# A change to a kernel

A Trainium2 kernel in raw Bass. Each change is traced through the code before it is run; then its result is given, and at the end why.

## The inputs

From the reference program:

~~~python
kernel_name = 'mk_gnn_resnorm_d1_gnn_r8_827ac8'
_drawn_inputs = setup_inputs
def setup_inputs(seed: int=0):
    np.random.seed(seed)
    _w = jnp.asarray
    def _rec_inputs():
        import jax
        import jax.numpy as jnp
        _gk = jax.random.key(seed)
        x = -0.000202 + 1 * jax.random.normal(jax.random.fold_in(_gk, 1), (12500, 64), jnp.float32)
        src = jax.random.randint(jax.random.fold_in(_gk, 2), (200000,), 0, 12500, jnp.int32)
        dst = jnp.minimum((12500 * jax.random.uniform(jax.random.fold_in(_gk, 3), (200000,)) ** 2.0).astype(jnp.int32), 99999)
        _o = jnp.argsort(dst, stable=True)
        src = src[_o]
        dst = dst[_o]
        edge_attr_41 = -0.000138925 + 0.999911 * jax.random.normal(jax.random.fold_in(_gk, 12), (200000, 41), jnp.float32)
        return (x, src, dst, edge_attr_41)
    x, src, dst, edge_attr_41 = _rec_inputs()
    def _L0_gnn_setup():
        import jax, jax.numpy as jnp
        import numpy as np
        N_NODES = 12500
        N_EDGES = 150000
        NODE_F = 64
        EDGE_F = 41
        EPS = 1e-05
        def _bn(x, gamma, beta):
            m = x.mean(axis=0)
            v = x.var(axis=0)
            return gamma * (x - m) * jax.lax.rsqrt(v + EPS) + beta
        key = jax.random.key(seed)
        ks = jax.random.split(key, 12)
        cat = 2 * NODE_F + EDGE_F
        return {'node_feats': jax.random.normal(ks[0], (N_NODES, NODE_F), dtype=jnp.float32), 'edge_feats': jax.random.normal(ks[1], (N_EDGES, EDGE_F), dtype=jnp.float32), 'src': jax.random.randint(ks[2], (N_EDGES,), 0, N_NODES, dtype=jnp.int32), 'dst': jax.random.randint(ks[3], (N_EDGES,), 0, N_NODES, dtype=jnp.int32), 'W1': jax.random.normal(ks[4], (NODE_F, cat), dtype=jnp.float32) / np.sqrt(cat), 'b1': jnp.zeros((NODE_F,), dtype=jnp.float32), 'W2': jax.random.normal(ks[5], (NODE_F, cat), dtype=jnp.float32) / np.sqrt(cat), 'b2': jnp.zeros((NODE_F,), dtype=jnp.float32), 'g1': jnp.ones((NODE_F,), dtype=jnp.float32), 'bt1': jnp.zeros((NODE_F,), dtype=jnp.float32), 'g2': jnp.ones((NODE_F,), dtype=jnp.float32), 'bt2': jnp.zeros((NODE_F,), dtype=jnp.float32), 'g3': jnp.ones((NODE_F,), dtype=jnp.float32), 'bt3': jnp.zeros((NODE_F,), dtype=jnp.float32)}
    _L0_gnn_all = _L0_gnn_setup()
    _L0_gnn_in = {k: v for k, v in _L0_gnn_all.items() if k in ('W1', 'b1', 'W2', 'b2', 'g1', 'bt1', 'g2', 'bt2', 'g3', 'bt3')}
    del _L0_gnn_all
    return {'x': x, 'src': src, 'dst': dst, 'edge_attr_41': edge_attr_41, 'L0_gnn_W1': _L0_gnn_in['W1'], 'L0_gnn_b1': _L0_gnn_in['b1'], 'L0_gnn_W2': _L0_gnn_in['W2'], 'L0_gnn_b2': _L0_gnn_in['b2'], 'L0_gnn_g1': _L0_gnn_in['g1'], 'L0_gnn_bt1': _L0_gnn_in['bt1'], 'L0_gnn_g2': _L0_gnn_in['g2'], 'L0_gnn_bt2': _L0_gnn_in['bt2'], 'L0_gnn_g3': _L0_gnn_in['g3'], 'L0_gnn_bt3': _L0_gnn_in['bt3']}
def setup_inputs(seed=0):
    import zlib
    import numpy as np
    out = dict(_drawn_inputs(seed))
    spreads = {'L0_gnn_b1': (0.0, 2.0),
     'L0_gnn_b2': (0.0, 0.1),
     'L0_gnn_g1': (1.0, 0.6),
     'L0_gnn_bt1': (0.0, 0.8),
     'L0_gnn_g2': (1.0, 0.6),
     'L0_gnn_bt2': (0.0, 2.0),
     'L0_gnn_g3': (1.0, 0.2),
     'L0_gnn_bt3': (0.0, 0.1)}
    factors = {}
    for name, (base, spread) in spreads.items():
        noise = np.random.default_rng([zlib.crc32(name.encode()), seed]).standard_normal(out[name].shape)
        drawn = base * np.exp(spread * noise) if base else spread * noise
        out[name] = jnp.asarray(drawn.astype(out[name].dtype))
    for name, factor in factors.items():
        out[name] = (out[name] * factor).astype(out[name].dtype)
    return out
~~~

## The kernel

This version passes the check below. Parts that the changes do not touch are left out, as marked.

~~~python
import numpy as np
import concourse.bass as bass
from concourse import mybir
from contextlib import ExitStack
F32 = mybir.dt.float32
I32 = mybir.dt.int32
ALU = mybir.AluOpType
ACT = mybir.ActivationFunctionType
AX = mybir.AxisListType
N_NODES, N_EDGES, F, EDGE_F = 12500, 200000, 64, 41
EPS = 1e-5
P = 128
HALF = 512
TILES = HALF // P
GROUPS = N_EDGES // (2 * HALF)
CHUNK = 3
CHUNKS = GROUPS // CHUNK
T_HALF = (N_EDGES - GROUPS * 2 * HALF) // 2
T_P = 80
T_TILES = T_HALF // T_P
HALVES = 2 * GROUPS + 2
# ... lines 22 to 24 left out
N_PAD = NODE_TILES * P
WIN = 84
# ... lines 27 to 38 left out
        self.half, self.tile, self.tiles = half, tile, half // tile
FULL, RAGGED = Halves(HALF, P), Halves(T_HALF, T_P)
def after(eng, sem, count):
    if isinstance(count, int) and count <= 0:
        return
    eng.wait_ge(sem, count)
def rounds(eng, total, slots, body):
    for s in range(slots):
        body(s, s, 0)
    turns = total // slots
    with eng.Fori(1, turns) as i:
        for s in range(slots):
            body(i * slots + s, s, i)
    for s in range(total - turns * slots):
        body(turns * slots + s, s, turns)
class Item:
    def __init__(self, c, slot, turn):
        self.c, self.slot, self.turn = c, slot, turn
        ragged = isinstance(c, int) and c == CHUNKS
        self.size, self.groups = (RAGGED, 1) if ragged else (FULL, CHUNK)
    def cols(self, buf):
        return buf[:] if self.size is FULL else buf[:, 0, 0:self.size.half]
def pipeline(eng, slots, lag, body):
    def step(t, s, turn):
        def back(k):
            c = t - k
            if isinstance(c, int) and not 0 <= c <= CHUNKS:
                return None
            return Item(c, (s - k) % slots, turn + (s - k) // slots)
        body(back)
# ... lines 69 to 76 left out
def build(nc, xt, x_nodes, src_t, src_r, dst_t, dst_r, dst_h, dst_hr, e_main,
          x, w_dst, w_src, w_edges, norms, out):
    ctx = ExitStack()
    with ctx:
        def dram(name, shape, dt=F32):
# ... lines 82 to 88 left out
        edge_mem = dram("edge_mem", [GROUPS, P, HALF])
        near_mem = dram("near_mem", [GROUPS, P, TILES * WIN])
        edge_mem_r = dram("edge_mem_r", [P, T_HALF])
        def keep(name, shape, dt=F32):
            return ctx.enter_context(nc.sbuf_tensor(name, shape, dt))
        def sem(name):
            return ctx.enter_context(nc.semaphore(name))
        def chunk_of(c):
            return edge_mem[bass.ds(c * CHUNK, CHUNK)].rearrange("k p w -> p k w")
        ident = keep("ident", [P, P])
        fold = keep("fold", [P, P])
        base_s = keep("base_s", [1, HALVES], I32)
        base_c = keep("base_c", [1, CHUNKS + 1, 8], I32)
        flag = keep("flag", [1, 1], I32)
        beyond = keep("beyond", [1, 1])
        flag3 = keep("flag3", [1, 1], I32)
        rel = keep("rel", [P, GROUPS, 2 * TILES])
        rel_r = keep("rel_r", [T_P, 2 * T_TILES])
        dst_tf = keep("dst_tf", [P, GROUPS, 2 * TILES])
        dst_rf = keep("dst_rf", [T_P, 2 * T_TILES])
        iota_row = keep("iota_row", [P, WIN])
        gb = keep("gb", [P, 6])
        bn1 = keep("bn1", [P, 2])
        bn2 = keep("bn2", [P, 2])
        bn3 = keep("bn3", [P, 2])
        tmp = keep("tmp", [P, 12])
        bumps = sem("bumps")
        agg = keep("agg", [P, N_PAD])
        C_SLOTS = 12
# ... lines 118 to 124 stand in the diff
            def sb(name, shape, dt=F32):
                return stage.enter_context(nc.sbuf_tensor(name, shape, dt))
            S = 4
            src_idx = sb("src_idx", [P, GROUPS, 2 * TILES], I32)
            src_idx_r = sb("src_idx_r", [T_P, 2 * T_TILES], I32)
            idx_pair = [sb(f"idx{s}", [P, 2, 2 * TILES], I32) for s in range(2)]
            idx = [idx_pair[s // 2][:, s % 2] for s in range(S)]
            rows = [sb(f"rows{s}", [P, TILES, 2, F]) for s in range(S)]
# ... lines 133 to 135 left out
            with_w = [sb(f"with_w{s}", [P, 2, F]) for s in range(S)]
            hot = [into_pair[s // 2][0:WIN, s % 2] for s in range(S)]
            e_in = [into_pair[s][WIN:WIN + E_ROWS] for s in range(2)]
            q_in = [with_w[s][0:Q_ROWS] for s in range(S)]
            d_in = sb("d_in", [WIN, 2, 2, HALF])
            near_pair = [sb(f"near_one{s}", [P, 2, TILES, WIN]) for s in range(2)]
# ... lines 142 to 148 left out
            stats = sb("stats", [P, GROUPS + 1, 6])
# ... lines 150 to 158 left out
            more = s_all[:, 4:7].rearrange("p s k w -> p (s k w)")
# ... lines 160 to 173 left out
            xg_ps = [stage.enter_context(nc.psum_tensor(f"xg_ps{s}", [P, HALF], F32)) for s in range(3)]
            node_ps = stage.enter_context(nc.psum_tensor("node_ps", [P, HALF], F32))
# ... lines 176 to 181 left out
            iota_ps = node_ps[:, HALVES:HALVES + WIN]
            tiles_in, tiles_cast, places_made, iota_set, near_made = (
                sem(n) for n in ("tiles_in", "tiles_cast", "places_made", "iota_set", "near_made"))
# ... lines 185 to 196 left out
            ahead = [sem(f"ahead{s}") for s in range(S)]
# ... lines 198 to 215 left out
            def _(sp):
# ... lines 217 to 229 left out
                for row, main, ragged in ((base_f, low[:, 0, :], low_r[:, 0, :]), (base_i, low_i[:], low_ri[:]),
                                          (reach, low[:, 2, :], low_r[:, 2, :])):
                    sp.dma_start(row[:, 0:2 * GROUPS].rearrange("a (p h) -> (a p) h", p=D_ROWS), main).then_inc(bases_out, 16)
                    sp.dma_start(row[:, 2 * GROUPS:].rearrange("a (p h) -> (a p) h", p=2), ragged).then_inc(bases_out, 16)
                sp.wait_ge(bases_out, 8 * 16)
                sp.dma_start(base_s[:], base_i).then_inc(bases_in, 16)
# ... lines 236 to 242 stand in the diff
                    sp.dma_start(early[n] if n < EARLY else s_in[n - EARLY], chunk_of(c)).then_inc(z_ahead, 16)
                def store_near(j, s):
                    sp.wait_ge(near_made, j + 1)
                    sp.dma_start(near_mem[bass.ds(j * 2, 2)].rearrange("k p w -> p k w"),
                                 near_pair[s][:].rearrange("p k t n -> p k (t n)")).then_inc(near_stored[s], 16)
                def spread_dst(j):
                    after(sp, hot_ready, j * 2)
                    if isinstance(j, int) and j == PAIRS_OF - 1:
                        sp.dma_start(d_in[:, 0], dst_f[:, j * 4 * HALF:MAIN].rearrange("a (h w) -> a h w", h=2).partition_broadcast(WIN)
                                     ).then_inc(d_loaded, 16)
                        sp.dma_start(d_in[:, 1, :, 0:T_HALF], dst_f[:, MAIN:].rearrange("a (h w) -> a h w", h=2).partition_broadcast(WIN)
                                     ).then_inc(d_loaded, 16)
                    else:
                        sp.dma_start(d_in[:].rearrange("p q h w -> p (q h w)"), dst_f[:, bass.ds(j * 4 * HALF, 4 * HALF)].partition_broadcast(WIN)
                                     ).then_inc(d_loaded, 16)
                def four_bases(i):
                    _, bases = nc.values_load_multi_w_load_instructions(
                        base_s[:, bass.ds(i * 2 * S, 2 * S)], engines=[mybir.EngineType.SP], min_val=0, max_val=N_PAD - WIN,
                        skip_runtime_bounds_check_because="the bases are clipped to this range where they are made")
                    return bases
                def load(j, s, bases, general):
# ... lines 264 to 272 left out
                    sp.dma_start(e_in[s], e_main[bass.ds(j, 1)].rearrange("a r q h w -> (a r) q h w")).then_inc(loaded[s], 16)
                    if not general:
                        for q in range(2):
                            sp.dma_start(q_in[2 * s + q][:, 0, :], q_table[bass.ds(bases[4 * s + 2 * q], Q_ROWS), :]).then_inc(q_low[2 * s + q], 16)
                    if general:
                        for q in range(2):
                            with sp.Fori(0, WINDOWS) as w:
                                sp.wait_ge(win_used, (j * 2 + q) * WINDOWS + w + 1)
                                sp.dma_start(qw_in[:], q_table[bass.ds(w * WIN, WIN), :]).then_inc(win_loaded, 16)
                def all_groups(general):
# ... lines 283 to 290 left out
                    else:
                        for j in range(PAIRS_OF):
                            if j % 2 == 0:
                                bases = four_bases(j // 2)
# ... lines 295 to 301 left out
                    sp.wait_ge(z_ahead, 16 * (EARLY + C_SLOTS))
# ... lines 303 to 311 left out
            def _(gp):
                def gather(j, g, s, size, table):
                    first = isinstance(g, int) and g < 2 * S
                    if s % 2 == 0 and not first:
                        gp.wait_ge(idx_ready, j - 3 + (isinstance(j, int) and j == PAIRS_OF - 1))
# ... lines 317 to 347 left out
            def _(pe):
                pe.wait_ge(w_in, 16)
                pe.wait_ge(w_in2, (4 + S) * 16)
                for n in range(BLOCKS):
                    pe.wait_ge(x_loaded[n], 16)
                    for i, part in enumerate(PARTS_OF_BLOCK):
                        after(pe, v_copied if i % 2 else p_copied, (n - 1) * 2 + i // 2 + 1)
                        for b in range(part.start, part.stop):
                            mm = pe.matmul(both_ps[i][:, b - part.start], x_in[n][:, b, :], w_both[:], start=True, stop=True)
# ... lines 357 to 361 left out
                def window(to, s, w, which, height, first, last):
                    for h in range(2):
                        mm = pe.matmul(to[h * F:(h + 1) * F, 0:w], which(h)[0:height], into_z[s][0:height, h, 0:w], start=first, stop=last)
                    return mm
                def group(g, s, turn, size, general):
# ... lines 367 to 398 left out
                    if isinstance(g, int) and g < S:
                        after(pe, xg_ready, g - 1)
                        for t in range(size.tiles):
                            mm = pe.transpose(xg_ps[s][:, t * size.tile:(t + 1) * size.tile], edges(t), eye)
                        mm.then_inc(turned, 1)
                        pe.wait_ge(xg_ready, g + 1)
                        mm = pe.matmul(to[:, 0:w], w_rows, xg[s % 2][:, 0:w], start=False, stop=True)
                    else:
                        after(pe, z_copied, g - S + 1)
                        for t in range(size.tiles):
                            mm = pe.transpose(xg_ps[s][:, t * size.tile:(t + 1) * size.tile], edges(t), eye)
# ... lines 410 to 450 left out
                def copy_rows(g, s, size):
                    act.wait_ge(turned, g + 1)
                    after(act, z_ready, g - 1)
                    act.activation(xg[s % 2][:, 0:size.half], xg_ps[s][:, 0:size.half], ACT.Copy).then_inc(xg_ready, 1)
# ... lines 455 to 506 left out
            def _(v):
# ... lines 508 to 560 left out
                def near_of(j, s, turn):
                    if isinstance(j, int) and j == PAIRS_OF - 1:
                        to, places, shape = near_pair[s][:, 0], rel[:, GROUPS - 1:GROUPS, 0:TILES], [P, TILES, WIN]
                        places = places.rearrange("p k (t a) -> p (k t) a", a=1)
                        row = iota_ps.rearrange("p (a n) -> p a n", a=1)
                    else:
                        to, places, shape = near_pair[s][:], rel[:, bass.ds(j * 2, 2), 0:TILES], [P, 2, TILES, WIN]
                        places = places.rearrange("p k (t a) -> p k t a", a=1)
                        row = iota_ps.rearrange("p (a b n) -> p a b n", a=1, b=1)
                    after(v, near_stored[s], 16 * turn)
                    v.tensor_tensor(to, row.broadcast_to(shape), places.broadcast_to(shape), ALU.is_equal).then_inc(near_made, 1)
                def make_hot(g, s, turn, size, general):
                    if s % 2 == 0:
                        v.wait_ge(d_loaded, 32 * turn + 16 * (s // 2) + (32 if isinstance(g, int) and g == GROUPS - 1 else 16))
                    if not general:
                        shape = [WIN, 2, size.half]
# ... lines 577 to 579 left out
                    else:
                        v.sem_inc(bumps, 1)
                        with v.Fori(0, WINDOWS) as k:
                            v.wait_ge(win_used, g * WINDOWS + k + 1)
                            for h in range(2):
                                hots = v.tensor_scalar(hot[s][:, h, 0:size.half], d_in[:, s % 2, h, 0:size.half],
                                                       win_col[0:WIN, bass.ds(k, 1)], None, ALU.is_equal)
                            hots.then_inc(win_hot, 1)
                        v.wait_ge(win_hot, g * WINDOWS + WINDOWS)
                        v.sem_inc(hot_ready, 1)
                def group(g, s, turn, size, general):
# ... lines 591 to 602 left out
                    else:
                        v.wait_ge(z_ready, g + 1)
                        v.tensor_tensor(z, z, xg_ps[s][:, part], ALU.add).then_inc(z_copied, 1)
                    v.wait_ge(z_copied, g + 1)
                    v.bn_stats(stats[:, bass.ds(g, 1), :].rearrange("p a k -> p (a k)"), z_sb[s][:, 0:size.half]).then_inc(z_counted, 1)
# ... lines 608 to 611 left out
                def all_groups(general):
# ... lines 613 to 621 left out
                    v.bn_aggr(tmp[:, 10:12], stats[:, 0:COUNTED, :]).then_inc(summed_up, 1)
                    v.wait_ge(summed_up, 1)
                    v.tensor_scalar(summary[:, 0:1], tmp[:, 10:11], 0.0, float(COUNTED * HALF), ALU.mult, ALU.add).then_inc(summed_up, 1)
# ... lines 625 to 640 left out
        stage = ExitStack()
        with stage:
            def sb(name, shape, dt=F32):
                return stage.enter_context(nc.sbuf_tensor(name, shape, dt))
            s_buf_r = sb("s_buf_r", [P, T_HALF])
            more_pair = [sb(f"more{n}", [P, 2 * CHUNK, HALF]) for n in range(MORE // 2)]
            more = [more_pair[n // 2][:, n % 2 * CHUNK:(n % 2 + 1) * CHUNK] for n in range(MORE)]
            more_loaded = [sem(f"more_loaded{n}") for n in range(MORE // 2)]
            more_kept = sem("more_kept")
            S, FIRST = C_SLOTS, EARLY + MORE
            stats = sb("stats2", [P, GROUPS + 1, 6])
            pair_ps = stage.enter_context(nc.psum_tensor("pair_ps", [P, 512], F32))
            z_loaded = [sem(f"z_loaded{s}") for s in range(S)]
            r_loaded, gated, s_counted, s_kept = sem("r_loaded"), sem("gated"), sem("s_counted"), sem("s_kept")
            aggr, paired, rooted, bn2_steps = sem("aggr2"), sem("paired2"), sem("rooted2"), sem("bn2_steps")
            high = sb("high", [P, 2])
            high_count = sb("high_count", [1, 1])
            ones_col = sb("ones_col", [P, 1])
# ... lines 659 to 682 stand in the diff
                    sp.wait_ge(gated, EARLY + 2 * n + 2)
                    sp.dma_start(chunk_pair(n), more_pair[n][:]).then_inc(more_kept, 16)
                sp.wait_ge(s_kept, 16 * EARLY)
                sp.wait_ge(more_kept, 16 * (MORE // 2))
            @blk.scalar
            def _(act):
                for n in range(EARLY):
                    act.activation(early[n], early[n], ACT.Sigmoid, scale=bn1[:, 0:1], bias=bn1[:, 1:2]).then_inc(gated, 1)
                for n in range(MORE):
                    if n % 2 == 0:
                        act.wait_ge(more_loaded[n // 2], 16)
                    act.activation(more[n], more[n], ACT.Sigmoid, scale=bn1[:, 0:1], bias=bn1[:, 1:2]).then_inc(gated, 1)
                def gate(n, c, s, turn):
                    after(act, z_loaded[s], 16 * turn)
                    act.activation(s_in[s], s_in[s], ACT.Sigmoid, scale=bn1[:, 0:1], bias=bn1[:, 1:2]).then_inc(gated, 1)
                in_order(act, gate)
                act.wait_ge(r_loaded, 16)
                act.activation(s_buf_r[:], s_buf_r[:], ACT.Sigmoid, scale=bn1[:, 0:1], bias=bn1[:, 1:2]).then_inc(gated, 1)
                act.wait_ge(aggr, 3)
                act.activation(tmp[:, 7:8], tmp[:, 6:7], ACT.Sqrt).then_inc(rooted, 1)
                act.preload_act_table_set("natural_log_exp_and_others")
# ... lines 704 to 709 stand in the diff
            @blk.vector
            def _(v):
# ... lines 712 to 728 stand in the diff
                v.bn_stats(stats[:, GROUPS, :], s_buf_r[:]).then_inc(s_counted, 1)
                norm_coefficients(v, stats[:], s_counted, CHUNKS + 1, gb[:, 2:3], gb[:, 3:4], bn2,
                                  tmp, pair_ps, aggr, paired, rooted, bn2_steps)
                v.tensor_tensor(high[:, 0:1], bn2[:, 0:1], bn2[:, 1:2], ALU.add).then_inc(high_steps, 1)
                v.wait_ge(high_steps, 1)
                v.tensor_tensor(high[:, 0:1], high[:, 0:1], bn2[:, 1:2], ALU.max).then_inc(high_steps, 1)
                v.wait_ge(high_steps, 2)
                v.tensor_scalar(high[:, 1:2], high[:, 0:1], PLAIN_MAX, None, ALU.is_ge).then_inc(high_set, 1)
                v.wait_ge(highs, 1)
                v.tensor_tensor(high_count[:], pair_ps[0:1, 2:3], beyond[:], ALU.add).then_inc(high_steps, 1)
                v.wait_ge(high_steps, 3)
# ... lines 740 to 747 stand in the diff
                pe.wait_ge(ones_set, 3)
                pe.wait_ge(high_set, 1)
                pe.matmul(pair_ps[0:1, 2:3], high[:, 1:2], ones_col[:], start=True, stop=True).then_inc(highs, 1)
        stage = ExitStack()
# ... lines 752 to 758 stand in the diff
            near_by_half = [near[s][:].rearrange("p (k h t) n -> p k h t n", k=CHUNK, h=2) for s in range(2)]
            near_w = near[0]
            lin = near[1][:].rearrange("p j n -> p (j n)")[:, 0:CHUNK * HALF].rearrange("p (k w) -> p k w", k=CHUNK)
# ... lines 762 to 795 stand in the diff
                    pipeline(eng, S, lag, lambda back: step(back, False))
                with eng.Else():
                    pipeline(eng, S, lag, lambda back: step(back, True))
                eng.nop()
            @blk.sync
            def _(sp):
                def step(back, general):
                    m = back(0)
                    if m and not here(m):
                        after(sp, h_ready, m.c - S + 1)
                        sp.dma_start(m.cols(s_in[m.slot]), chunk_of(m.c) if m.size is FULL else edge_mem_r).then_inc(z_loaded[m.slot], 16)
                    m = back(S)
                    if m and m.size is FULL and not general:
                        after(sp, summed, (m.c - 1) * CHUNK)
                        sp.dma_start(near_by_half[m.slot % 2][:, :, 0].rearrange("p k t n -> p k (t n)"),
                                     near_mem[bass.ds(m.c * CHUNK, CHUNK)].rearrange("k p w -> p k w")).then_inc(near_loaded[m.slot % 2], 16)
                by_path(sp, S, step)
            @blk.scalar
            def _(act):
# ... lines 815 to 846 stand in the diff
                def step(back, general):
                    if m := back(1):
                        gp.wait_ge(maxed if general else logged, m.c + 1)
                        gp.tensor_tensor(m.cols(h_buf[m.slot % H]), m.cols(h_buf[m.slot % H]), m.cols(s_in[m.slot]), ALU.mult).then_inc(h_ready, 1)
                by_path(gp, 1, step)
            @blk.tensor
            def _(pe):
                def window_sums(m, k, hots):
# ... lines 855 to 882 stand in the diff
                                with pe.Fori(0, WINDOWS) as w:
                                    pe.wait_ge(win_near, g * WINDOWS + w + 1)
                                    window_sums(m, k, near_w).then_inc(win_summed, 1)
                                pe.wait_ge(win_summed, (g + 1) * WINDOWS)
                                pe.sem_inc(summed, 1)
                by_path(pe, 3, step)
            @blk.vector
            def _(v):
# ... lines 891 to 897 stand in the diff
                def dst_of(m, table, table_r, k):
                    if m.size is RAGGED:
                        return table_r[:]
# ... lines 901 to 917 stand in the diff
                        v.wait_ge(summed, g + 1)
                        after(v, win_added, g)
                        add(m, k, 0, bases[2 * k])
                        add(m, k, 1, bases[2 * k + 1]).then_inc(win_added, 1)
                def bases_of(m):
                    row = base_c[:, m.c, 0:2 * m.groups]
                    _, bases = nc.values_load_multi_w_load_instructions(
                        row, engines=[mybir.EngineType.DVE], min_val=0, max_val=N_PAD - WIN,
# ... lines 926 to 949 stand in the diff
                        v.wait_ge(logged, m.c + 1)
                        v.wait_ge(lined, m.c + 1)
                        v.tensor_tensor(m.cols(h_buf[m.slot % H]), m.cols(h_buf[m.slot % H]), m.cols(lin), ALU.max).then_inc(maxed, 1)
                    copy_rows(back(2))
                    if m := back(3):
                        part = win_rel[0:m.size.tile, 0:2 * m.size.tiles]
                        for k in range(m.groups):
                            g = m.c * CHUNK + k
                            with v.Fori(0, WINDOWS) as w:
                                v.wait_ge(win_added, g * WINDOWS + w + 1)
                                v.tensor_scalar(part, dst_of(m, dst_tf, dst_rf, k), win_start[0:m.size.tile, bass.ds(w, 1)],
                                                None, ALU.subtract).then_inc(rel_made, 1)
                                v.wait_ge(rel_made, g * WINDOWS + w + 1)
                                equal(near_w[0:m.size.tile, 0:2 * m.size.tiles, :], part).then_inc(win_near, 1)
                                v.wait_ge(win_summed, g * WINDOWS + w + 1)
                                add(m, k, 0, w * WIN)
                                add(m, k, 1, w * WIN).then_inc(win_added, 1)
                    if m := back(0):
# ... lines 968 to 974 stand in the diff
                    all_plain()
                with v.Else():
                    v.sem_inc(win_added, 1)
                    pipeline(v, S, 3, step_general)
                v.nop()
        chunks.close()
        stage = ExitStack()
        with stage:
            def sb(name, shape, dt=F32):
                return stage.enter_context(nc.sbuf_tensor(name, shape, dt))
# ... lines 985 to 987 left out
            PARTS = [slice(c, min(c + COLS, N_HALF)) for c in range(0, N_HALF, COLS)]
            N = len(PARTS)
# ... lines 990 to 1003 left out
            stats = sb("stats3", [P, N, 6])
            shift = sb("shift", [P, 1])
            y_ps = [stage.enter_context(nc.psum_tensor(f"y_ps{s}", [P, 512], F32)) for s in range(S)]
# ... lines 1007 to 1012 left out
            centred, squared, averaged, logged, inverted, inv_squared, multiplied, divided, refined, stored = (
# ... lines 1014 to 1027 left out
            def _(gp):
                gp.memset(eps[:], EPS).then_inc(averages, 1)
                gp.memset(average[:], 0.0).then_inc(averages, 1)
                gp.wait_ge(averages, 2)
                for h in range(2):
                    lanes = slice(h * F, (h + 1) * F)
                    gp.memset(average[lanes, lanes], 1.0 / F).then_inc(averages, 1)
                gp.wait_ge(averages, 4)
                gp.tensor_tensor(centre[:], ident[:], average[:], ALU.subtract).then_inc(centres, 1)
                gp.wait_ge(centres, 1)
                gp.tensor_tensor(centre_x[:], centre[:], centre[:], ALU.add).then_inc(centres, 1)
                def finish(n):
                    if n % 2 == 1:
                        return
                    gp.wait_ge(divided, n + 1)
                    gp.wait_ge(refined, n + 1)
                    gp.tensor_tensor(y[:, PARTS[n]], y[:, PARTS[n]], refine[n % V][:, 0:width(n)], ALU.mult).then_inc(normed[0], 1)
                for n in range(N):
                    part = inv_dev[n % S][:, 0:width(n)]
                    gp.wait_ge(inverted, n + 1)
# ... lines 1048 to 1054 left out
            def _(pe):
                for n in range(N):
                    after(pe, f_counted, n - S + 1)
                    after(pe, f_copied, n - S + 1)
                    for h in range(2):
                        mm = pe.matmul(y_ps[n % S][h * F:(h + 1) * F, 0:width(n)], fold[:, 0:F],
# ... lines 1061 to 1147 left out
    def step(ins):
        n[0] += 1
        ins.then_inc(steps, 1)
        v.wait_ge(steps, n[0])
# ... lines 1152 to 1214 left out
~~~

## The check

Each version is built for the chip and then run in the instruction-level simulator with its race detector on. The run must end, and the outputs must be finite and agree with the reference within bounds. A version can fail by a data race, a semaphore race, a deadlock, NaN or inf, wrong values, a read of memory that it has not written, or a refusal by the build. The simulator fills memory that was never written with NaN and refuses most reads of bytes that still belong to an earlier tile.

## Change 1, to the kernel above

~~~diff
--- before.py
+++ after.py
@@ -118,7 +118,12 @@
         chunks = ctx.enter_context(ExitStack())
         s_all = chunks.enter_context(nc.sbuf_tensor("s_all", [P, C_SLOTS, CHUNK, HALF], F32))
         s_in = [s_all[:, s] for s in range(C_SLOTS)]
-        EARLY, MORE = 8, 8
+        READY_RUNS, GATE_RUNS = (range(18, 24), range(36, 42), range(54, 58)), (
+            range(12, 18), range(24, 30), range(30, 36), range(42, 48), range(48, 54), range(58, 64), range(64, CHUNKS + 1))
+        READY = [c for run in READY_RUNS for c in run]
+        GATED = [c for run in GATE_RUNS for c in run]
+        EARLY = 8
+        MORE = len(READY) - EARLY
         early = [agg[:, n * CHUNK * HALF:(n + 1) * CHUNK * HALF].rearrange("p (k w) -> p k w", k=CHUNK) for n in range(EARLY)]
         stage = ExitStack()
         with stage:
@@ -236,7 +241,7 @@
                 sp.dma_start(reach_row[:], reach).then_inc(bases_in, 16)
                 sp.dma_start(base_all[:], base_f.rearrange("a h -> (a h)").partition_broadcast(P)).then_inc(bases_in, 16)
                 def fetch_ahead(n):
-                    c = C_SLOTS + n + (MORE if n >= EARLY else 0)
+                    c = READY[n] if n < EARLY else GATED[n - EARLY]
                     last = ((c + 1) * CHUNK - 1) // 2
                     for s in range(2):
                         sp.wait_ge(z_stored[s], 16 * ((last - s) // 2 + 1))
@@ -659,24 +664,26 @@
             high_steps, high_set, highs = (sem(n) for n in ("high_steps", "high_set", "highs"))
             MAIN_CHUNKS = CHUNKS - S - FIRST
             def in_order(eng, body):
-                rounds(eng, MAIN_CHUNKS, S, lambda n, s, turn: body(n, n + S + FIRST, s, turn))
+                for n in range(MAIN_CHUNKS):
+                    body(n, GATED[n], n % S, n // S)
                 for n in range(MAIN_CHUNKS, MAIN_CHUNKS + S):
                     body(n, n % S, n % S, n // S)
             blk = stage.enter_context(nc.Block())
             @blk.sync
             def _(sp):
                 def load(n, c, s, turn):
-                    if isinstance(n, int) and n < S:
+                    if n < S:
                         return
                     after(sp, s_counted, FIRST + n - S + 1)
                     sp.dma_start(s_in[s], chunk_of(c)).then_inc(z_loaded[s], 16)
                 def chunk_pair(n):
-                    return edge_mem[(S + EARLY + 2 * n) * CHUNK:(S + EARLY + 2 * n + 2) * CHUNK].rearrange("k p w -> p k w")
+                    c = READY[EARLY + 2 * n]
+                    return edge_mem[c * CHUNK:(c + 2) * CHUNK].rearrange("k p w -> p k w")
                 for n in range(MORE // 2):
                     sp.dma_start(more_pair[n][:], chunk_pair(n)).then_inc(more_loaded[n], 16)
                 for n in range(EARLY):
                     sp.wait_ge(gated, n + 1)
-                    sp.dma_start(chunk_of(S + n), early[n]).then_inc(s_kept, 16)
+                    sp.dma_start(chunk_of(READY[n]), early[n]).then_inc(s_kept, 16)
                 in_order(sp, load)
                 sp.dma_start(s_buf_r[:], edge_mem_r).then_inc(r_loaded, 16)
                 for n in range(MORE // 2):
@@ -704,6 +711,8 @@
             @blk.gpsimd
             def _(gp):
                 gp.memset(ones_col[:], 1.0).then_inc(ones_set, 1)
+                gp.tensor_copy(base_c[:, 0:CHUNKS, 0:2 * CHUNK], base_s[:, 0:2 * GROUPS].rearrange("a (c j) -> a c j", c=CHUNKS))
+                gp.tensor_copy(base_c[:, CHUNKS, 0:2], base_s[:, 2 * GROUPS:])
                 gp.wait_ge(s_counted, EARLY)
                 gp.wait_ge(s_kept, 16 * EARLY)
                 gp.memset(agg[:], 0.0)
@@ -712,17 +721,17 @@
                 for n in range(EARLY):
                     v.wait_ge(gated, n + 1)
                     for k in range(CHUNK):
-                        ins = v.bn_stats(stats[:, (C_SLOTS + n) * CHUNK + k, :], early[n][:, k, :])
+                        ins = v.bn_stats(stats[:, READY[n] * CHUNK + k, :], early[n][:, k, :])
                     ins.then_inc(s_counted, 1)
                 for n in range(MORE):
                     v.wait_ge(gated, EARLY + n + 1)
                     for k in range(CHUNK):
-                        ins = v.bn_stats(stats[:, (S + EARLY + n) * CHUNK + k, :], more[n][:, k, :])
+                        ins = v.bn_stats(stats[:, READY[EARLY + n] * CHUNK + k, :], more[n][:, k, :])
                     ins.then_inc(s_counted, 1)
                 def count(n, c, s, turn):
                     v.wait_ge(gated, FIRST + n + 1)
                     for k in range(CHUNK):
-                        ins = v.bn_stats(stats[:, bass.ds(c * CHUNK + k, 1), :].rearrange("p a k -> p (a k)"), s_in[s][:, k, :])
+                        ins = v.bn_stats(stats[:, c * CHUNK + k, :], s_in[s][:, k, :])
                     ins.then_inc(s_counted, 1)
                 in_order(v, count)
                 v.wait_ge(gated, CHUNKS + 1)
@@ -740,8 +749,6 @@
                 v.tensor_scalar(high_count[:], high_count[:], 0.5, None, ALU.is_ge).then_inc(high_steps, 1)
                 v.wait_ge(high_steps, 4)
                 v.tensor_copy(flag3[:], high_count[:])
-                v.tensor_copy(base_c[:, 0:CHUNKS, 0:2 * CHUNK], base_s[:, 0:2 * GROUPS].rearrange("a (c j) -> a c j", c=CHUNKS))
-                v.tensor_copy(base_c[:, CHUNKS, 0:2], base_s[:, 2 * GROUPS:])
             @blk.tensor
             def _(pe):
                 pair_sums(pe, fold, tmp, pair_ps, aggr, paired)
@@ -752,7 +759,7 @@
         with stage:
             def sb(name, shape, dt=F32):
                 return stage.enter_context(nc.sbuf_tensor(name, shape, dt))
-            H, BATCH, KEPT = 6, 6, C_SLOTS + EARLY + MORE
+            H = 6
             h_buf = [sb(f"h_buf{s}", [P, CHUNK, HALF]) for s in range(H)]
             h_rows = [sb(f"h_rows{s}", [P, CHUNK, TILES, P]) for s in range(2)]
             near = [sb(f"near{s}", [P, CHUNK * 2 * TILES, WIN]) for s in range(2)]
@@ -762,34 +769,25 @@
             near_loaded = [sem(f"near_loaded{s}") for s in range(2)]
             win_start = sb("win_start", [P, WINDOWS])
             win_rel = sb("win_rel", [P, 2 * TILES])
-            turn_ps = [stage.enter_context(nc.psum_tensor(f"turn_ps{s}", [P, TILES, P], F32)) for s in range(4)]
-            sum_ps = [stage.enter_context(nc.psum_tensor(f"sum_ps{s}", [P, 512], F32)) for s in range(CHUNK)]
-            iota_ps = stage.enter_context(nc.psum_tensor("iota_ps", [P, 512], F32))
+            turn_ps = [stage.enter_context(nc.psum_tensor(f"turn_ps{s}", [P, CHUNK, TILES, P], F32)) for s in range(2)]
+            sum_ps = [stage.enter_context(nc.psum_tensor(f"sum_ps{s}", [P, 512], F32)) for s in range(2)]
+            iota_ps = sum_ps[0][:, CHUNK * WIN:(CHUNK + 1) * WIN]
             iota_set = sem("iota_set3")
             loads_so_far = [(MAIN_CHUNKS + S - 1 - s) // S for s in range(S)]
             gated = sem("gated3")
             cleared, raised, capped, logged, lined, maxed, h_ready = (
                 sem(n) for n in ("cleared", "raised", "capped", "logged", "lined", "maxed", "h_ready"))
-            rows_by_act = sem("rows_by_act")
             h_turned, rows_ready, near_ready, summed, rel_made, win_near, win_summed, win_added = (
                 sem(n) for n in ("h_turned", "rows_ready", "near_ready", "summed", "rel_made", "win_near", "win_summed", "win_added"))
-            def turn_of(m, k):
-                return turn_ps[(m.slot * CHUNK + k) % 4]
-            def helped(c):
-                return isinstance(c, int) and c < KEPT
-            def wait_rows(eng, c, k):
-                if helped(c):
-                    if k == 1:
-                        after(eng, rows_by_act, c + 1)
-                    else:
-                        after(eng, rows_ready, 2 * c + 1 + k // 2)
-                else:
-                    eng.wait_ge(rows_ready, c * CHUNK - KEPT + k + 1)
+            def sum_of(m, k, h):
+                return sum_ps[m.slot % 2][h * F:(h + 1) * F, k * WIN:(k + 1) * WIN]
             def here(m):
                 return isinstance(m.c, int) and m.c < S
             def ready(m):
-                return isinstance(m.c, int) and m.c < KEPT
+                return m.c < S or m.c in READY
             blk = stage.enter_context(nc.Block())
+            def item(c):
+                return Item(c, c % S, c // S)
             def by_path(eng, lag, step):
                 rare = eng.value_load(flag3[:], min_val=0, max_val=1)
                 with eng.If(rare < 1):
@@ -815,32 +813,38 @@
                 def gate(m):
                     act.wait_ge(z_loaded[m.slot], 16 * m.turn + 16 * loads_so_far[m.slot])
                     act.activation(m.cols(s_in[m.slot]), m.cols(s_in[m.slot]), ACT.Sigmoid, scale=bn1[:, 0:1], bias=bn1[:, 1:2]).then_inc(gated, 1)
-                def step(back, general):
-                    if m := back(1):
-                        act.wait_ge(capped if general else raised, m.c + 1)
-                        act.activation(m.cols(h_buf[m.slot % H]), m.cols(h_buf[m.slot % H]), ACT.Ln, bias=1.0).then_inc(logged, 1)
-                    if (m := back(0)) and m.slot % BATCH == KEPT % BATCH and not ready(m):
-                        act.preload_act_table_set("sigmoid_and_others")
-                        for k in range(BATCH):
-                            if ahead := back(-k):
-                                gate(ahead)
-                        act.preload_act_table_set("natural_log_exp_and_others")
-                    if (m := back(3)) and helped(m.c):
-                        act.wait_ge(h_turned, m.c * CHUNK + 2)
-                        after(act, summed, (m.c - 2) * CHUNK + 2)
-                        act.activation(h_rows[m.slot % 2][:, 1], turn_of(m, 1)[:], ACT.Copy).then_inc(rows_by_act, 1)
-                    if m := back(0):
-                        if not ready(m):
-                            act.wait_ge(gated, m.c - KEPT + 1)
-                        elif not here(m):
-                            act.wait_ge(z_loaded[m.slot], 16 * m.turn + 16 * loads_so_far[m.slot])
-                        after(act, h_turned, (m.c - H + 1) * CHUNK)
-                        act.activation(m.cols(h_buf[m.slot % H]), m.cols(s_in[m.slot]), ACT.Exp, scale=bn2[:, 0:1], bias=bn2[:, 1:2]).then_inc(raised, 1)
-                        if general:
-                            after(act, maxed, m.c)
-                            act.activation(m.cols(lin), m.cols(s_in[m.slot]), ACT.Identity,
-                                           scale=bn2[:, 0:1], bias=bn2[:, 1:2]).then_inc(lined, 1)
-                by_path(act, 1, step)
+                def raise_chunk(m, general):
+                    if not ready(m):
+                        act.wait_ge(gated, GATED.index(m.c) + 1)
+                    elif not here(m):
+                        act.wait_ge(z_loaded[m.slot], 16 * m.turn + 16 * loads_so_far[m.slot])
+                    after(act, h_turned, (m.c - H + 1) * CHUNK)
+                    act.activation(m.cols(h_buf[m.slot % H]), m.cols(s_in[m.slot]), ACT.Exp, scale=bn2[:, 0:1], bias=bn2[:, 1:2]).then_inc(raised, 1)
+                    if general:
+                        after(act, maxed, m.c)
+                        act.activation(m.cols(lin), m.cols(s_in[m.slot]), ACT.Identity,
+                                       scale=bn2[:, 0:1], bias=bn2[:, 1:2]).then_inc(lined, 1)
+                def log_chunk(m, general):
+                    act.wait_ge(capped if general else raised, m.c + 1)
+                    act.activation(m.cols(h_buf[m.slot % H]), m.cols(h_buf[m.slot % H]), ACT.Ln, bias=1.0).then_inc(logged, 1)
+                def all_chunks(general):
+                    for c in range(CHUNKS + 1):
+                        if c > 0:
+                            log_chunk(item(c - 1), general)
+                        for run in GATE_RUNS:
+                            if c == run[0]:
+                                act.preload_act_table_set("sigmoid_and_others")
+                                for one in run:
+                                    gate(item(one))
+                                act.preload_act_table_set("natural_log_exp_and_others")
+                        raise_chunk(item(c), general)
+                    log_chunk(item(CHUNKS), general)
+                rare = act.value_load(flag3[:], min_val=0, max_val=1)
+                with act.If(rare < 1):
+                    all_chunks(False)
+                with act.Else():
+                    all_chunks(True)
+                act.nop()
             @blk.gpsimd
             def _(gp):
                 gp.iota(win_start[:], [[WIN, WINDOWS]], base=0, channel_multiplier=0, allow_small_or_imprecise_dtypes=True).then_inc(cleared, 1)
@@ -855,28 +859,27 @@
                     n = m.size
                     for t in range(n.tiles):
                         for h in range(2):
-                            mm = pe.matmul(sum_ps[k][h * F:(h + 1) * F, 0:WIN], h_rows[m.slot % 2][0:n.tile, k, t, h * F:(h + 1) * F],
+                            mm = pe.matmul(sum_of(m, k, h), h_rows[m.slot % 2][0:n.tile, k, t, h * F:(h + 1) * F],
                                            hots[0:n.tile, h * n.tiles + t, :], start=(t == 0), stop=(t == n.tiles - 1))
                     return mm
                 def step(back, general):
                     if m := back(2):
                         pe.wait_ge(h_ready, m.c + 1)
+                        after(pe, rows_ready, m.c - 1)
                         for k in range(m.groups):
-                            if not isinstance(m.c, int) or m.c * CHUNK + k >= 4:
-                                wait_rows(pe, m.c - 2 if k == 0 else m.c - 1, (k + 2) % CHUNK)
                             for t in range(m.size.tiles):
-                                mm = pe.transpose(turn_of(m, k)[0:m.size.tile, t, :], h_buf[m.slot % H][:, k, t * m.size.tile:(t + 1) * m.size.tile], ident[:])
+                                mm = pe.transpose(turn_ps[m.slot % 2][0:m.size.tile, k, t, :], h_buf[m.slot % H][:, k, t * m.size.tile:(t + 1) * m.size.tile], ident[:])
                             mm.then_inc(h_turned, 1)
                     if m := back(3):
                         if not general:
                             pe.wait_ge(near_ready, m.c + 1)
                             if m.size is FULL:
                                 pe.wait_ge(near_loaded[m.slot % 2], 16 * (m.turn * (S // 2) + m.slot // 2 + 1))
+                        pe.wait_ge(rows_ready, m.c + 1)
                         for k in range(m.groups):
                             g = m.c * CHUNK + k
-                            wait_rows(pe, m.c, k)
                             if not general:
-                                after(pe, win_added, g - CHUNK + 1)
+                                after(pe, win_added, g - 2 * CHUNK + 1)
                                 window_sums(m, k, near[m.slot % 2][:, 2 * TILES * k:2 * TILES * (k + 1)]).then_inc(summed, 1)
                             else:
                                 pe.sem_inc(bumps, 1)
@@ -891,7 +894,7 @@
                 def equal(hots, places):
                     shape = list(hots.shape)
                     n = len(shape) - 2
-                    row, at = iota_ps[0:shape[0], 0:WIN], places
+                    row, at = iota_ps[0:shape[0], :], places
                     row = row.rearrange("p (a n) -> p a n", a=1) if n == 1 else row.rearrange("p (a b n) -> p a b n", a=1, b=1)
                     at = at.rearrange("p (j a) -> p j a", a=1) if n == 1 else at.rearrange("p k (j a) -> p k j a", a=1)
                     return v.tensor_tensor(hots, row.broadcast_to(shape), at.broadcast_to(shape), ALU.is_equal)
@@ -901,17 +904,15 @@
                     return table[:, bass.ds(m.c * CHUNK + k, 1), :].rearrange("p g j -> p (g j)")
                 def add(m, k, h, base):
                     lanes = agg[h * F:(h + 1) * F, bass.ds(base, WIN)]
-                    return v.tensor_tensor(lanes, lanes, sum_ps[k][h * F:(h + 1) * F, 0:WIN], ALU.add)
-                def copy_group(m, k):
-                    if m and k < m.groups and not (helped(m.c) and k == 1):
-                        g = m.c * CHUNK + k
-                        v.wait_ge(h_turned, g + 1)
-                        after(v, summed, g - 2 * CHUNK + 1)
-                        at = (slice(0, m.size.tile), slice(0, m.size.tiles))
-                        v.tensor_copy(h_rows[m.slot % 2][:, k][at], turn_of(m, k)[at]).then_inc(rows_ready, 1)
+                    return v.tensor_tensor(lanes, lanes, sum_of(m, k, h), ALU.add)
                 def copy_rows(m):
-                    for k in range(CHUNK):
-                        copy_group(m, k)
+                    if m:
+                        v.wait_ge(h_turned, m.c * CHUNK + m.groups)
+                        after(v, summed, (m.c - 1) * CHUNK)
+                        if m.size is FULL:
+                            v.tensor_copy(h_rows[m.slot % 2][:], turn_ps[m.slot % 2][:]).then_inc(rows_ready, 1)
+                        else:
+                            v.tensor_copy(h_rows[m.slot % 2][0:T_P, 0, 0:T_TILES], turn_ps[m.slot % 2][0:T_P, 0, 0:T_TILES]).then_inc(rows_ready, 1)
                 def add_group(m, k, bases):
                     if m and k < m.groups:
                         g = m.c * CHUNK + k
@@ -926,24 +927,22 @@
                         skip_runtime_bounds_check_because="the bases are clipped to this range where they are made")
                     return bases
                 def all_plain():
-                    def item(c):
-                        return Item(c, c % S, c // S) if 0 <= c <= CHUNKS else None
+                    def chunk(c):
+                        return item(c) if 0 <= c <= CHUNKS else None
                     bases = None
                     for t in range(CHUNKS + 4):
-                        rows, sums, hots = item(t - 2), item(t - 3), item(t - 1)
-                        copy_group(rows, 0)
-                        copy_group(rows, 1)
+                        rows, sums, hots = chunk(t - 2), chunk(t - 3), chunk(t - 1)
+                        copy_rows(rows)
                         add_group(sums, 0, bases)
-                        copy_group(rows, 2)
                         add_group(sums, 1, bases)
+                        coming = bases_of(rows) if rows else None
+                        add_group(sums, 2, bases)
                         if m := hots:
                             after(v, summed, (m.c - 1) * CHUNK)
                             if m.size is RAGGED:
                                 equal(near[m.slot % 2][0:T_P, 0:2 * T_TILES, :], rel_r[:]).then_inc(near_ready, 1)
                             else:
                                 equal(near_by_half[m.slot % 2][:, :, 1], rel[:, m.c * CHUNK:(m.c + 1) * CHUNK, TILES:]).then_inc(near_ready, 1)
-                        coming = bases_of(rows) if rows else None
-                        add_group(sums, 2, bases)
                         bases = coming
                 def step_general(back):
                     if m := back(1):
@@ -968,7 +967,7 @@
                         v.wait_ge(raised, m.c + 1)
                         v.tensor_scalar(m.cols(h_buf[m.slot % H]), m.cols(h_buf[m.slot % H]), EXP_CAP, None, ALU.min).then_inc(capped, 1)
                 v.wait_ge(cleared, 1)
-                v.tensor_copy(iota_ps[:, 0:WIN], iota_row[:]).then_inc(iota_set, 1)
+                v.tensor_copy(iota_ps, iota_row[:]).then_inc(iota_set, 1)
                 v.wait_ge(iota_set, 1)
                 rare = v.value_load(flag3[:], min_val=0, max_val=1)
                 with v.If(rare < 1):
~~~

### Trace

1. Hunks in order.
- `READY_RUNS`, `GATE_RUNS`, `READY`, `GATED` are new, and `MORE` becomes `len(READY) - EARLY`.
- `fetch_ahead` picks chunks from `READY` and `GATED`; it fills `early` and `s_in` and counts on `z_ahead`.
- The second stage's `in_order` becomes a Python loop over `GATED`; `chunk_pair`, the `s_kept` stores and the `stats` rows of the `early` and `more` chunks are indexed through `READY`.
- The two `base_c` copies move from VectorE to GpSimd, in two hunks.
- `BATCH`, `KEPT`, `rows_by_act`, `helped`, `wait_rows` and `turn_of` go.
- `turn_ps` becomes two tensors of `[P, CHUNK, TILES, P]`; `sum_ps` drops from three to two; `iota_ps` becomes a slice of `sum_ps[0]`; `sum_of` is new.
- ScalarE gets an unrolled `all_chunks` that gates by `GATE_RUNS`.
- TensorE waits on `rows_ready` per chunk, and on `win_added` at `g - 2 * CHUNK + 1`.
- VectorE makes one `copy_rows` per chunk, `equal` moves behind the third `add_group`, and the `iota_ps` fill uses the slice.

2. Constants. `GROUPS` = 200000 // 1024 = 195, `CHUNKS` = 65, `TILES` = 4, `WIN` = 84, `S` = 12. `READY` holds 6 + 6 + 4 = 16 chunks, so `MORE` = 8 and `FIRST` = 16. `GATED` holds 6 × 6 + 2 = 38 entries, the last being the ragged chunk 65. `MAIN_CHUNKS` = 65 − 12 − 16 = 37, so `GATED[0..36]` covers the full chunks and ends at 64. With chunks 0 to 11 from the last twelve trips, 12 + 16 + 37 = 65 chunks are each counted once, and every `stats` row has a writer.

3. Do the pairs stay contiguous? `READY[8..15]` = 38, 39, 40, 41, 54, 55, 56, 57, and `chunk_pair(n)` starts at 38, 40, 54 and 56, two chunks each. That agrees with `stats[:, READY[EARLY + n] * CHUNK + k, :]`. `early` holds 18 to 23, 36 and 37, stored back after `sp.wait_ge(gated, n + 1)`. `fetch_ahead(8..19)` loads `GATED[0..11]` into slots 0 to 11, which is what `in_order` expects for n < 12. The `z_stored` wait is computed from `c` itself. The sigmoid chunks in `edge_mem` are exactly those for which `ready(m)` holds.

4. `base_c` on GpSimd. Both operands are SBUF int32 on partition 0, which GpSimd may access. `base_s` was loaded in the first block. The two copies write rows 0 to 64 and row 65, which are disjoint. The reader, `bases_of`, stands in the third block; the lines between blocks carry no printed semaphore, and the values are clipped below `N_PAD`.

5. PSUM space. One `turn_ps` is 3 × 4 × 128 × 4 B = 6144 B, three banks. Two take six banks and the two `sum_ps` take two more: 16384 B, exactly eight banks. It fits. Each transpose writes 128 columns inside bank `k`.

6. `turn_ps` reuse. Chunk c writes `turn_ps[c % 2]` after `after(pe, rows_ready, m.c - 1)`, which means copies 0 to c − 2 are complete. For c = 2 the wait is 1, the copy of chunk 0; for c = 65 it is 64, the copy of chunk 63. `copy_rows` waits for `h_turned` at `m.c * CHUNK + m.groups`: 3 for chunk 0, 196 for chunk 65, all of the chunk's transposes. `after(v, summed, (m.c - 1) * CHUNK)` protects `h_rows[c % 2]` from the matmuls of chunk c − 2. These banks are guarded whole.

7. ScalarE gating. At c = 12, `gate` needs loads of chunks 12 to 17, and the load of 17 needs `h_ready` ≥ 6, which needs only `logged` of chunk 5. At c = 30 the load of 35 needs `h_ready` ≥ 24, and chunk 23 is logged by then. At c = 64 the load of 65 needs 54. `GATED.index(m.c) + 1` equals the running count of gates. No wait cycle appears here.

8. Can TensorE write a `sum_ps` bank while VectorE reads it? `sum_of(m, k, h)` places group k at columns 84k to 84k + 83 of `sum_ps[m.slot % 2]`, so all three groups of a chunk now share one bank. Before the change each k had its own tensor. Each group covers partitions 0 to 63 for h = 0 and 64 to 127 for h = 1, so all four quadrants.

9. Run chunk 0 on the plain path. TensorE waits `rows_ready` ≥ 1. For g = 0, 1, 2 the count `g - 2 * CHUNK + 1` is −5, −4, −3, so `after` emits nothing. The eight matmuls of group 0 run and raise `summed` to 1; those of group 1 follow at once into columns 84 to 167. VectorE's `add_group(sums, 0, bases)` has `v.wait_ge(summed, g + 1)`, that is 1, and then `add` reads columns 0 to 83 of `sum_ps[0]`. Nothing makes group 1's matmuls wait for that read, and nothing makes the read wait for `summed` ≥ 3.

10. A middle and a late trip. For chunk 10, g = 30, 31, 32 wait for `win_added` ≥ 25, 26, 27, the adds of chunk 8. Group 31 may therefore write `sum_ps[0]` while the add of group 30 reads it. Group 30 also starts once add 24 is done, while adds 25 and 26 in that bank are not yet ordered before it. Chunk 64 behaves the same with g = 192, 193, 194 in bank `sum_ps[0]`. The Trainium skill, "PSUM — Partial Sum Buffer", states that two engines on one bank and quadrant collide even on disjoint columns, and that guarding must go by bank and quadrant, not by address. The pair is unordered on every chunk.

11. `iota_ps` is columns 252 to 335 of the same bank `sum_ps[0]`. At trip t, `equal` for chunk t − 1 follows the three adds of chunk t − 3 and waits for `summed` ≥ 3(t − 2). TensorE may then be summing chunk t − 2. At t = 4 that is chunk 2, written to `sum_ps[0]` while `equal` for chunk 3 reads `iota_ps`: a second unordered pair in that bank. The iota values survive `start=True`, since the same page says the flag clears bits and leaves data.

12. Accumulation. The groups of one bank run one after another on TensorE. h = 0 and h = 1 sit on different quadrants, and each group finishes its four tiles before the next `start` clears the bits. The sums themselves are right. The bytes of `sum_of` are reused only after the add of group g − 6, which the new wait covers.

13. Build matters. `ready` evaluates `m.c in READY` and is now called only with integer chunks from `item(c)`. The new `copy_rows` reads 1536 elements across three banks, which the skill's errata notes allow in one instruction on trn2. `KEPT` and `BATCH` have no printed use left. Which path `flag3` selects rests on lines left out; on the general path `near_w` is still built from `iota_ps` in the shared bank, there after `win_added`.

14. Weighing. Indices, counts, space and the wait chains close, so a refusal, a hang or wrong values are unlikely. The fault met first is the unordered TensorE write and VectorE read of bank `sum_ps[0]` at chunk 0, groups 0 and 1, repeated at every full chunk of the plain path; the `iota_ps` read ranks second. The forecast is a PSUM bank conflict reported as a race. A pass would need the check to order by bytes only, or the general path to be taken.

Verdict before the run: it fails with a data race (chance of passing: 22 in 100).

### Result

The version failed with a data race.

~~~text
PsumBankConflict: PSUM bank conflict (core 0): PE WRITE(sum_ps0) and the earlier DVE READ(sum_ps0) both use PSUM bank 6, partitions 0-31, and nothing orders them: the earlier instruction is DVE instruction #1044 and engine PE is only synchronized with DVE instructions through #1043.
Prior Instruction I-20782 : DVE TensorTensor out=[dt.float32@near1_set+336:[[2016, 128], [672, 3], [1, 336]]] in=[dt.float32@sum_ps0_set+252:[[512, 128], [0, 3], [0, 4], [1, 84]], dt.float32@rel_set+28:[[1560, 128], [8, 3], [1, 4], [0, 84]]] op=AluOpType.is_equal  update:S[near_ready]++1
Current Instruction I-13799 :  PE Matmult wait:S[rows_ready]>=1 out=[dt.float32@sum_ps0_set:[[512, 64], [1, 84]]] in=[dt.float32@near0_set:[[2016, 128], [1, 84]], dt.float32@h_rows0_set:[[1536, 128], [1, 64]]] start_tensor_calc=True stop_tensor_calc=False tile_size=(128, 64) tile_position=(0, 0) 
~~~

## Trying a fix

Step 11's pair, two trips earlier: DVE instruction #1044 reads `sum_ps0_set+252` for chunk 1 (`rel_set+28`), while PE, synchronized only through #1043, opens chunk 0. Reading `iota_row` from SBUF removes it; the add-against-matmul pairs of steps 9 and 10 need waits by whole chunk.

~~~diff
--- before.py
+++ after.py
@@ -772,6 +772,4 @@
             turn_ps = [stage.enter_context(nc.psum_tensor(f"turn_ps{s}", [P, CHUNK, TILES, P], F32)) for s in range(2)]
             sum_ps = [stage.enter_context(nc.psum_tensor(f"sum_ps{s}", [P, 512], F32)) for s in range(2)]
-            iota_ps = sum_ps[0][:, CHUNK * WIN:(CHUNK + 1) * WIN]
-            iota_set = sem("iota_set3")
             loads_so_far = [(MAIN_CHUNKS + S - 1 - s) // S for s in range(S)]
             gated = sem("gated3")
@@ -880,5 +878,5 @@
                             g = m.c * CHUNK + k
                             if not general:
-                                after(pe, win_added, g - 2 * CHUNK + 1)
+                                after(pe, win_added, (m.c - 1) * CHUNK)
                                 window_sums(m, k, near[m.slot % 2][:, 2 * TILES * k:2 * TILES * (k + 1)]).then_inc(summed, 1)
                             else:
@@ -895,5 +893,5 @@
                     shape = list(hots.shape)
                     n = len(shape) - 2
-                    row, at = iota_ps[0:shape[0], :], places
+                    row, at = iota_row[0:shape[0], :], places
                     row = row.rearrange("p (a n) -> p a n", a=1) if n == 1 else row.rearrange("p (a b n) -> p a b n", a=1, b=1)
                     at = at.rearrange("p (j a) -> p j a", a=1) if n == 1 else at.rearrange("p k (j a) -> p k j a", a=1)
@@ -917,5 +915,5 @@
                     if m and k < m.groups:
                         g = m.c * CHUNK + k
-                        v.wait_ge(summed, g + 1)
+                        v.wait_ge(summed, m.c * CHUNK + m.groups)
                         after(v, win_added, g)
                         add(m, k, 0, bases[2 * k])
@@ -968,6 +966,4 @@
                         v.tensor_scalar(m.cols(h_buf[m.slot % H]), m.cols(h_buf[m.slot % H]), EXP_CAP, None, ALU.min).then_inc(capped, 1)
                 v.wait_ge(cleared, 1)
-                v.tensor_copy(iota_ps, iota_row[:]).then_inc(iota_set, 1)
-                v.wait_ge(iota_set, 1)
                 rare = v.value_load(flag3[:], min_val=0, max_val=1)
                 with v.If(rare < 1):
~~~

No hot build touches PSUM now. Each add waits for all sums of its chunk, and chunk c's matmuls wait for `win_added` at 3(c − 1), every add through chunk c − 2, so each sum bank changes hands whole. Two banks still let chunk c + 1 sum during chunk c's adds; the new waits close no cycle. The ragged count is 196. The remaining risk is a later fault in third-stage code that this conflict hid. A pass is likely. Chance of passing: 85 in 100.

The patched version passed the check.

The run confirms the patched version under the check; it was not run on a chip. The `iota_row` read cures the reported pair, and the `summed` wait cures step 9's and step 10's group 31 against add 30; no run tested the hunks separately. False in part: the pairs of "steps 9 and 10 need waits": step 10's adds 25 and 26 were already ordered before group 30, so the `win_added` edit is redundant. "No hot build touches PSUM now" holds only for the third block: `near_of` still reads `iota_ps`. Given up: adding a group during its chunk's later sums. For the `iota_ps` pair alone, TensorE could instead await the next chunk's `near_ready` before the sums of an even chunk (not run); the adds would still need the `summed` wait.

## Why change 1 failed

Before the change, `iota_ps` was a tensor of its own and each k had its own `sum_ps` tensor, so no matmul wrote the bank of the iota row. The rule is in the Trainium skill, "PSUM — Partial Sum Buffer": two engines on one bank and quadrant collide even on disjoint columns. A chip would raise `PSUM_COLLISION` and could read wrong values when the two overlap (not run).

The trace in hindsight. Step 11 found the pair, but step 14 ranked it second. False: step 14, "The fault met first is ... groups 0 and 1"; the `equal` of chunk 1 at t = 2 meets chunk 0's first matmul, before any add (t = 3). Step 11's t = 4 is a later instance. Also false: step 10, "adds 25 and 26 in that bank are not yet ordered before it". Group 30 also waits for `near_ready` ≥ 11 and `rows_ready` ≥ 11, raised by the `equal` (t = 11) and the copy (t = 12) of chunk 10, and both follow the three adds of chunk 8 (t = 11) in VectorE's order. Step 10's "unordered on every chunk" does not hold for the ragged chunk 65, which has one group and so no later group to meet its add. Also false: step 3, "exactly those for which `ready(m)` holds"; `ready` also holds for chunks 0 to 11, whose sigmoid values stay in `s_in` and are not stored to `edge_mem`. That does no harm, since the third block's loads skip them by `here(m)`. Step 9's group-against-add conflict follows from the code, was not reached in the failing run, and is closed in the patched version. Step 4 rested on unprinted block ordering and step 13 on left-out `flag3` lines; the message shows the plain path and bank-level checking.

To carry over. When a change packs a constant or several results into one PSUM bank, list every read and write of that bank by each engine from the first trip on. Check that every two accesses by different engines that share a quadrant of the bank are ordered, by waits together with each engine's program order, whatever their columns.
